# A change to a kernel

A Trainium2 kernel in raw Bass. Each change is traced through the code before it is run; then its result is given, and at the end why.

## The kernel

This version passes the check below. Parts that the changes do not touch are left out, as marked.

~~~python
from contextlib import ExitStack
import numpy as np
import concourse.bass as bass
from concourse import mybir
F32 = mybir.dt.float32
I32 = mybir.dt.int32
F32R = mybir.dt.float32r
BF16 = mybir.dt.bfloat16
ALU = mybir.AluOpType
ACT = mybir.ActivationFunctionType
AX_X = mybir.AxisListType.X
P = 128
# ... lines 13 to 20 left out
JV = E // P
REST = E - JV * P
COL = 8
J = -(-(JV + 1) // COL) * COL
PAIR = 2 * P
CELLS = NT * NT
CELL_CHUNKS = (E + CELLS * (P - 1)) // P
CELL_CHUNKS = -(-CELL_CHUNKS // 8) * 8
# ... lines 29 to 31 left out
SPARE = 2
SPAN = 512 // (CELLS + 1)
SPANS = -(-J // SPAN)
# ... lines 35 to 43 left out
EARLY = CELL_CHUNKS // TURN // COL
def at_least(eng, semaphore, value):
    if not isinstance(value, int) or value > 0:
        eng.wait_ge(semaphore, value)
def numbered(names):
    return {name: n for n, name in enumerate(names)}
def build_gnn(nc, x_in, src_in, dst_in, attr_in, w_in, w1_in, w_self, w_neigh, b0, gamma0, beta0,
              w1_1, b1_1, w2_1, b2_1, w1_2, b1_2, w2_2, b2_2, w_ih, w_hh, b_ih, b_hh,
              gamma2, beta2, mean2, var2, w_3, b_3, out):
    cell_rows = nc.dram_tensor("cell_rows", (P * (CELL_CHUNKS + SPARE), 4), F32, kind="Internal").ap()
# ... lines 54 to 62 left out
    c_dram = [nc.dram_tensor(f"c{k}", (P, D), F32, kind="Internal").ap() for k in range(3)]
    z_dram = nc.dram_tensor("z", (P, NT * D), F32, kind="Internal").ap()
    ys_dram = nc.dram_tensor("ys", (P, NT * D), F32, kind="Internal").ap()
    adj3_dram = nc.dram_tensor("adj3", (P, AW), F32, kind="Internal").ap()
    w1e_dram = nc.dram_tensor("wt_w1e", (P, D), F32, kind="Internal").ap()
    with ExitStack() as ctx:
        def sb(name, shape, dt=F32):
            return ctx.enter_context(nc.sbuf_tensor(name, shape, dt))
        def sem(name):
            return ctx.enter_context(nc.semaphore(name))
        def sb_under(name, shape, dt):
            with nc.sbuf_tensor(name, shape, dt) as tensor:
                return tensor
        low = sb_under("low", [P, 4 * D + 4 * P], F32R)
        hot_dst = low[:, 4 * D:].rearrange("p (c f) -> p c f", c=4)
        low_part = low[:, 0:4 * D].rearrange("p (c f) -> p c f", c=4)
        parts3 = sb_under("parts3", [P, 2 * NT * D + 4 * NT * P], F32R)
        h3 = parts3[:, 0:2 * NT * D].rearrange("p (a s f) -> p a s f", a=2, s=NT)
        a3 = parts3[:, 2 * NT * D:].rearrange("p (b a s d) -> p b a s d", b=2, a=2, s=NT)
        def sb_behind(words, name, shape, dt):
            with nc.sbuf_tensor(name + "_before", [P, words], F32):
                return sb_under(name, shape, dt)
        gru_low = [sb_behind(low.shape[1] + b * KT * D, f"gru_low{b}", [P, KT, D], F32R) for b in range(6)]
        over_rows = low.shape[1] + 6 * KT * D + 4 * D
        turned_parts = sb_behind(low.shape[1] + 6 * KT * D, "turned_parts", [P, 2, 2, KT, P], F32R)
        agg_low = sb_behind(2 * AW - 8 * D, "agg_low", [P, 2, KT, P], F32R)
        spare_high = sb_behind(over_rows, "spare_high", [P, 9, D], F32R)
        arena = sb("arena", [P, 2 * AW + 3 * NT * D])
        adj = arena[:, 0:2 * AW]
        matrices = arena[:, 0:3 * AW].rearrange("p (m f) -> p m f", m=3)
        nodes = arena[:, 2 * AW:].rearrange("p (a t d) -> p a t d", a=3, t=NT)
        xs = nodes[:, 0]
        h = nodes[:, 1]
        g = arena[:, 2 * AW + 2 * NT * D:]
        ws_high = sb_under("ws_high", [P, 2, KT, D], F32R)
        ws = sb("ws", [P, 2, KT, D])
        high = sb_under("high", [P, 4, D], F32R)
        tiles = sb("tiles", [P, 4, D])
        vec = sb("vec", [P, 3, D])
        free = sb("free", [P, 2 * D + 2 * P])
        cellm = free[:, 0:CELL_CHUNKS * 4].rearrange("p (c w) -> p c w", c=CELL_CHUNKS)
        pay1 = sb("pay1", [P, J, 4])
        idx1 = sb("idx1", [P, J], I32)
        idx2 = sb("idx2", [P, J], I32)
        pay2 = sb("pay2", [P, J, 2])
        ident = sb("ident", [P, P])
        iota1 = sb("iota1", [P, P])
        ones = sb("ones", [P, 1])
        stats = sb("stats", [P, 6])
        mv = sb("mv", [P, NT, 2])
        rstd = sb("rstd", [P, NT])
        one_mv = sb("one_mv", [P, 2])
        one_rstd = sb("one_rstd", [P, 1])
        deg = sb("deg", [P, 2 * NT])
        invc = sb("invc", [P, NT])
        dinv = sb("dinv", [P, NT])
        dmask = sb("dmask", [P, NT])
        tabf = sb("tabf", [P, 4])
# ... lines 121 to 128 stand in the diff
        B1 = CELLS + 1
        B2 = NT + 1
        O_PARTS = [0, 9, 18, 27, SPANS]
        BATCHES = [0, 2, 6, 14, 24, SPANS]
        scur = [0]
        def sort_part(words, dt=F32):
            a = adj[:, scur[0]:scur[0] + words]
            scur[0] += words
            return a if dt is F32 else a.bitcast(dt)
        oh1 = sort_part(B1 * J // 2, BF16).rearrange("p (j b) -> p j b", j=J)
        picked = sort_part(2 * SPAN * B1).rearrange("p (a j b) -> p a j b", a=2, j=SPAN)
        row_of = sort_part(SPANS * P // 2, BF16).rearrange("p (g m) -> p g m", g=SPANS)
        later = sort_part((P + SPANS) // 2 + 1, BF16)
        below = sort_part(P // 2, BF16)
        ones_b = sort_part(P // 2, BF16)
        base_b = sort_part(B1 + 1, BF16)
        base_hi, base_lo = base_b[:, 0:B1], base_b[:, B1 + 1:2 * B1 + 1]
        oh = sort_part(B2 * J // 2, BF16).rearrange("p (b j) -> p b j", b=B2)
        cs = sort_part(B2 * J // 2, BF16).rearrange("p (b j) -> p b j", b=B2)
        sel = sort_part(B2 * J)
        assert scur[0] <= 2 * AW
        xf = xs.rearrange("p t d -> p (t d)")
        cursor = [0]
        def temp(words, dt=F32):
            a = xf[:, cursor[0]:cursor[0] + words]
            cursor[0] += words
            return a if dt is F32 else a.bitcast(dt)
        srci, dsti = temp(J, I32), temp(J, I32)
        t_i = temp(J, I32)
        t_j = temp(J, I32)
        st_f, dt_f = temp(J), temp(J)
        cell_b = temp(J // 2).bitcast(BF16)
        dt_b = temp(J // 2).bitcast(BF16)
        wt_t, w1t_t = temp(J), temp(J)
        sum_a, sum_b = temp(J), temp(J)
        iob = temp(52).bitcast(BF16)
        iob_f = temp(J)
        tri = temp(P)
        onesq = temp(P)
        ptot = temp(B2)
        pcum = temp(B2)
        before = temp(B1)
        base_i = temp(B1, I32)
        base_t = temp(B1, I32)
        cnts = temp(B1)
        cnti = temp(B1, I32)
        nsup = temp(B1)
        endp = temp(B1)
        offs = temp(B1)
        pidx = temp(3)
        cmp_t = temp(B1)
        assert cursor[0] <= NT * D
        assert GROUP * P + GROUP // 2 * 3 * P <= arena.shape[1] - 3 * AW
        spare = arena[:, 3 * AW:]
        ohs = spare[:, 0:GROUP * P].rearrange("p (c s) -> p c s", c=GROUP)
        ohd_a = spare[:, GROUP * P:(GROUP + 12) * P].rearrange("p (c m d) -> p c m d", c=4, m=3)
        ohd_b = tiles[:].rearrange("p b f -> p (b f)")[:, 0:12 * P].rearrange("p (c m d) -> p c m d", c=4, m=3)
        deg_parts = spare[:, 0:2 * NT * P].rearrange("p (m t d) -> p m t d", m=2, t=NT)
# ... lines 187 to 196 left out
        y0 = tiles[:, 2:4]
        hT = tiles[:, 0:2].rearrange("p b (k n) -> p b k n", k=KT)
        g1 = g[:, 0:NT * DH].rearrange("p (t f) -> p t f", t=NT)
        x1 = g[:, NT * DH:2 * NT * DH].rearrange("p (t f) -> p t f", t=NT)
        a1 = tiles[:, 2, :].rearrange("p (b f) -> p b f", b=2)
        a1T = tiles[:, 3, :].rearrange("p (b k n) -> p b k n", b=2, k=2)
        y1 = tiles[:, 0:2]
        w1_front = vec[:, 0].rearrange("p (k f) -> p k f", k=2)
        w1_back = pay1[:].rearrange("p j w -> p (j w)")[:, 0:2 * DH].rearrange("p (k f) -> p k f", k=2)
# ... lines 206 to 214 left out
        rows = adj_part(GROUP * D).rearrange("p (c f) -> p c f", c=GROUP)
        erow = adj_part(GROUP * EW).rearrange("p (c f) -> p c f", c=GROUP)
        erow_far = ws[:, 1].rearrange("p k f -> p (k f)")[:, 0:GROUP * EW].rearrange("p (c f) -> p c f", c=GROUP)
        erowT = adj_part(4 * P).rearrange("p (c f) -> p c f", c=4)
        w1e_sb = adj_part(D)
        def edge_rows(k, n=1):
            bank = erow if k % WIDE < GROUP else erow_far
            return bank[:, k % GROUP:k % GROUP + n]
        def lows(k):
            return k - k // 4
        hot_far = free[:, 2 * D:2 * D + 2 * P].rearrange("p (c f) -> p c f", c=2)
        gates = rows[:, 0:4]
        h2T_high, h2T_low = turned_parts[:, 0], turned_parts[:, 1]
        w1h_high, w1h_low = gru_low[0], gru_low[1]
        hT_high = high[:, 0:2].rearrange("p b (k n) -> p b k n", k=KT)
        acur[0] = 2 * AW - 8 * D
        vec2_start = acur[0]
        vec2 = adj_part(8 * D).rearrange("p (v f) -> p v f", v=8)
        assert acur[0] <= 2 * CELLS * P
        at3 = gru_end + 6 * D
        assert at3 >= parts3.shape[1] and at3 + 2 * NT * P <= vec2_start
        adj_part3 = adj[:, at3:at3 + 2 * NT * P].rearrange("p (b s d) -> p b s d", b=2, s=NT)
        b1_v, bx_v, by_v, bz_v, bw_v, cr_v, cz_v, cn_v = (vec2[:, k] for k in range(8))
        sc_v, sh_v = free[:, 0:D], free[:, D:2 * D]
        mean_v = vec[:, 2]
        var_v = tiles[:, 0]
        one_more = vec[:, 0]
        ering_high = sb_under("ering_high", [P, 2, D], F32R)
        ering = sb("ering", [P, COL, EW])
        assert over_rows + 9 * D <= vec2_start and low.shape[1] == (KT + 1) * D
        gru_high = [[ws_high[:, 0, k] for k in range(KT)],
                    [spare_high[:, 2 + k] for k in range(KT)],
                    [spare_high[:, n] for n in (0, 1, 6, 7)],
                    [ws_high[:, 1, k] for k in range(KT)],
                    [low[:, k * D:(k + 1) * D] for k in range(KT)],
                    [low[:, KT * D:(KT + 1) * D], spare_high[:, 8], ering_high[:, 0], ering_high[:, 1]]]
        loaded = sem("loaded")
        ends_loaded = sem("ends_loaded")
        edges_loaded = sem("edges_loaded")
        iota_ready = sem("iota_ready")
        sort_const = sem("sort_const")
        hot1_ready = sem("hot1_ready")
        weights_copied = sem("weights_copied")
        base_ready = sem("base_ready")
        raw_loaded = [sem(f"raw_loaded{k}") for k in range(2)]
        wt_stored = [sem(f"wt_stored{k}") for k in range(2)]
        vec_loaded = sem("vec_loaded")
        const_ready = sem("const_ready")
        zero_ready = sem("zero_ready")
        zeroed = sem("zeroed")
        cells_zeroed = sem("cells_zeroed")
        step = sem("step")
        totals_ready = sem("totals_ready")
        order_ready = [sem(f"order_ready{k}") for k in range(2)]
        sorted_all = sem("sorted_all")
        vec_folded = sem("vec_folded")
        x1_ready = sem("x1_ready")
        square_ready, root_ready = sem("square_ready"), sem("root_ready")
        sums_clear = sem("sums_clear")
# ... lines 274 to 281 stand in the diff
        e_scattered = [sem(f"e_scattered{k}") for k in range(COL)]
        x_free = sem("x_free")
        src_distance, src_hot = sem("src_distance"), sem("src_hot")
        dst_hot, weighted = sem("dst_hot"), sem("weighted")
        block_done, block_added = sem("block_done"), sem("block_added")
        adj3_stored = [sem(f"adj3_stored{k}") for k in range(4)]
        adj3_loaded = [sem(f"adj3_loaded{k}") for k in range(2)]
        deg_ready, dinv_ready = sem("deg_ready"), sem("dinv_ready")
        w2_loaded, m_stored = sem("w2_loaded"), sem("m_stored")
        b2_loaded, b2_ready = sem("b2_loaded"), sem("b2_ready")
        xe_loaded = [sem(f"xe_loaded{k}") for k in range(NT)]
        he_ready = sem("he_ready")
        he_stored = [sem(f"he_stored{k}") for k in range(4)]
        ye_stored = [sem(f"ye_stored{k}") for k in range(2)]
        z_loaded = [sem(f"z_loaded{k}") for k in range(2)]
        norm_ready = sem("norm_ready")
        ys_loaded = [sem(f"ys_loaded{k}") for k in range(2)]
        y_used = sem("y_used")
        high3, low3 = sem("high3"), sem("low3")
        p_loaded, w3_loaded = sem("p_loaded"), sem("w3_loaded")
        h_ready = sem("h_ready")
        w_loaded, w2_there = sem("w_loaded"), sem("w2_there")
        p_stored = [sem(f"p_stored{k}") for k in range(2)]
        g_ready = sem("g_ready")
        rows_passed = sem("rows_passed")
        g_landed = [sem(f"g_landed{k}") for k in range(GROUP)]
        erow_landed = [sem(f"erow_landed{k}") for k in range(WIDE // 4)]
        turned, turned_read = sem("turned"), sem("turned_read")
        hot_distance = sem("hot_distance")
        edge_mm, msg_added, high_ready, msg_ready = sem("edge_mm"), sem("msg_added"), sem("high_ready"), sem("msg_ready")
        hot_ready, summed, sums_added = sem("hot_ready"), sem("summed"), sem("sums_added")
        gru_loaded = sem("gru_loaded")
        weight_high, weight_low = sem("weight_high"), sem("weight_low")
        p_high, p_low = sem("p_high"), sem("p_low")
        w3_high, w3_low, agg_low_ready = sem("w3_high"), sem("w3_low"), sem("agg_low_ready")
        part_turned, part_high, part_low = sem("part_turned"), sem("part_high"), sem("part_low")
        b1_loaded = sem("b1_loaded")
        w1e_loaded = sem("w1e_loaded")
        vec2_loaded = sem("vec2_loaded")
        gate_in, gate_out = sem("gate_in"), sem("gate_out")
        x_done = sem("x_done")
        stored = sem("stored")
        blocks = [("w1h", 0), ("hh0", 0), ("hh1", 1), ("hh2", 2), ("w3", 0), ("ih0", 0), ("ih1", 1), ("ih2", 2),
                  ("neigh", 0), ("self", 0)]
        PREFIX2_AFTER = 5
        DINV_AFTER = 1
        BN_AFTER = 4
        BEHIND = 3
        act_jobs = []
        for n, (name, third) in enumerate(blocks):
            act_jobs += [("w", n, k) for k in range(5 if n == 0 else KT)]
            if name[0:2] == "ih":
                act_jobs += [("m", third, k) for k in range(KT)] + [("c", third)]
        for t in range(NT + 1):
            act_jobs += ([("hsT", t)] if t < NT else []) + ([("zs", t - 1)] if t else [])
        h1_jobs = ["deg0", "deg1", ("h1T", 0)]
        for t in range(NT):
            h1_jobs += ([("h1T", t + 1)] if t + 1 < NT else []) + [("g1", t)]
# ... lines 340 to 343 left out
        dve_jobs = ["before", "total"] + [("slot", g) for g in range(SPANS)] + ["prefix2", "tables"] + [("ys", t) for t in range(NT)]
# ... lines 345 to 373 left out
        def e_bank(k):
            return pb[(2, 3, 6, 7)[k % 4]]
        block = ctx.enter_context(nc.Block())
        def store_weights(sp, n):
            sp.wait_ge(act_read, wj[n])
            if n == 0:
                sp.dma_start(w1e_dram, tiles[:, 0]).then_inc(wt_stored[0], 16)
            sp.dma_start(wt_dram[blocks[n][0]], ws[:, n % 2].rearrange("p k f -> p (k f)")).then_inc(wt_stored[n % 2], 16)
        @block.sync
        def _(sp):
            def column(dst, src1d, done):
                sp.dma_start(dst[:, 0:JV], src1d[0:JV * P].rearrange("(p j) -> p j", j=JV)).then_inc(done, 16)
                sp.dma_start(dst[0:REST, JV:JV + 1], src1d[JV * P:E].rearrange("(p j) -> p j", j=1)).then_inc(done, 16)
            sp.wait_ge(const_ready, 1)
            column(srci, src_in, ends_loaded)
            column(dsti, dst_in, ends_loaded)
            column(wt_t, w_in, edges_loaded)
            column(w1t_t, w1_in.rearrange("e a -> (e a)"), edges_loaded)
            sp.wait_ge(zero_ready, 1)
            zc = (CELL_CHUNKS + SPARE) * 4
            sp.dma_start(cell_rows.rearrange("(p c) w -> p (c w)", p=P), h.rearrange("p t d -> p (t d)")[:, 0:zc]).then_inc(cells_zeroed, 16)
            for k in range(KT):
                sp.dma_start(b2_col[:, k:k + 1], b2_2[k * P:(k + 1) * P].rearrange("(p a) -> p a", a=1)).then_inc(b2_loaded, 16)
            zd = (DST_CHUNKS + SPARE) * EW
            part = zd // 6
            dz = dst_rows.rearrange("(p c) w -> p (c w)", p=P)
            for k in range(6):
                sp.dma_start(dz[:, k * part:(k + 1) * part], h.rearrange("p t d -> p (t d)")[:, 0:part]).then_inc(zeroed, 16)
            for n, (name, third) in enumerate(blocks):
                if n >= 2:
                    sp.wait_ge(for_act, wj[n - 2])
                wide = DE + D if name == "w1h" else D
                raw = raw_src[name]
                sp.dma_start(wst[:, n % 2, :, 0:wide],
                             raw[third * D:(third + 1) * D, :].rearrange("(o p) f -> p o f", p=P)).then_inc(raw_loaded[n % 2], 16)
                if n == 3:
                    sp.wait_ge(zeroed, 16 * 6)
                    sp.dma_start(w2_raw, w2_2.rearrange("(o p) f -> p o f", p=P)).then_inc(w2_loaded, 16)
                if 1 <= n <= len(stored_blocks):
                    store_weights(sp, n - 1)
                if n == len(blocks) - 1:
                    sp.wait_ge(b2_ready, 1)
                    for k, v in enumerate((b0, gamma0, beta0)):
                        sp.dma_start(vec[:, k], v.rearrange("(a f) -> a f", a=1).to_broadcast([P, D])).then_inc(vec_loaded, 16)
                    sp.wait_ge(sorted_all, 1)
                    sp.wait_ge(x_free, 1)
                    for t in range(NT):
                        m = P if t + 1 < NT else LAST
                        sp.dma_start(xs[0:m, t], x_in[t * P:t * P + m, :]).then_inc(xe_loaded[t], 16)
                if blocks[n - 2][0][0:2] == "ih":
                    gate = blocks[n - 2][1]
                    sp.wait_ge(act_read, A[("c", gate)] + 1)
                    sp.dma_start(wt_dram[f"m{gate}"], m_out.rearrange("p k f -> p (k f)")).then_inc(m_stored, 16)
                    sp.dma_start(c_dram[gate], c_out).then_inc(m_stored, 16)
            for t in range(1, NT + 2):
                if t <= NT:
                    sp.wait_ge(act_read, A[("zs", t - 1)] + 1)
                    sp.dma_start(z_dram[:, (t - 1) * D:t * D], he[:, (t - 1) % 4]).then_inc(he_stored[(t - 1) % 4], 16)
# ... lines 432 to 441 stand in the diff
            for q in range(2):
                sp.dma_start(ering[:, 4 * q:4 * q + 4, 0:DE], edge_v[:, 4 * q:4 * q + 4, :]).then_inc(e_loaded[q], 16)
            sp.wait_ge(for_dve, V[("ys", NT - 1)] + 1)
            for k in range(4):
                sp.wait_ge(he_stored[k], 16 * ((NT + 3 - k) // 4))
            sp.dma_start(ws[:].rearrange("p b k f -> p (b k f)"), z_dram[:, 0:2 * KT * D]).then_inc(z_loaded[0], 16)
            sp.wait_ge(dve_read, V[("ys", NT - 1)] + 1)
            w1_parts = w1_1.rearrange("(k p) f -> p k f", p=P)
            sp.dma_start(w1_front, w1_parts[:, 0:2]).then_inc(w_loaded, 16)
            sp.dma_start(w1_back, w1_parts[:, 2:4]).then_inc(w_loaded, 16)
            turns = J // COL
            def edge_turn(i, last):
                for q in range(2):
                    for k in range(4 * q, 4 * q + 4):
                        sp.wait_ge(e_scattered[k], 16 * i)
                    if not last or q == 0:
                        sp.dma_start(ering[:, 4 * q:4 * q + 4, 0:DE],
                                     edge_v[:, bass.ds(COL * i + 4 * q, 4), :]).then_inc(e_loaded[q], 16)
                    else:
                        k = JV - COL * i
                        sp.dma_start(ering[:, 4:k, 0:DE], edge_v[:, COL * i + 4:JV, :]).then_inc(e_loaded[q], 16)
                        sp.dma_start(ering[0:REST, k, 0:DE], attr_in[JV * P:E, :]).then_inc(e_loaded[q], 16)
            for i in range(1, EARLY):
                edge_turn(i, False)
            sp.wait_ge(block_added, CELL_CHUNKS)
            edges3 = [0, NT * D, (NT + 2 * KT) * D, 2 * NT * D, AW]
            def store3(k):
                part3 = slice(edges3[k], edges3[k + 1])
                sp.dma_start(adj3_dram[:, part3], matrices[:, 2, part3]).then_inc(adj3_stored[k], 16)
            store3(2)
            store3(0)
            sp.wait_ge(adj3_stored[2], 16)
            sp.dma_start(hf[:, 2 * KT * D:], z_dram[:, 2 * KT * D:]).then_inc(z_loaded[1], 16)
            store3(3)
            store3(1)
            for k in range(2):
                sp.wait_ge(ye_stored[k], 16 * (NT // 2))
            sp.wait_ge(adj3_stored[0], 16)
            for t in range(NT - 1):
                sp.dma_start(xs[:, t], x_in[t * P:(t + 1) * P, :]).then_inc(xe_loaded[t], 16)
            edge_turn(EARLY, False)
            sp.wait_ge(x_free, 2)
            sp.dma_start(xs[0:LAST, NT - 1], x_in[(NT - 1) * P:N, :]).then_inc(xe_loaded[NT - 1], 16)
            with sp.Fori(EARLY + 1, turns - 1) as i:
                edge_turn(i, False)
            edge_turn(turns - 1, True)
            sp.wait_ge(wt_stored[0], 16 * 4)
            sp.wait_ge(wt_stored[1], 16 * 2)
            sp.wait_ge(m_stored, 16 * 6)
            sp.wait_ge(for_dve, V[("a1", NT - 1)] + 1)
            sp.dma_start(b1_v, b1_2.rearrange("(a f) -> a f", a=1).to_broadcast([P, D])).then_inc(b1_loaded, 16)
            for v, row in ((bx_v, b_ih[0:D]), (by_v, b_ih[D:2 * D]), (bz_v, b_ih[2 * D:3 * D]),
                           (bw_v, b_hh[2 * D:3 * D]), (sc_v, gamma2), (sh_v, beta2)):
                sp.dma_start(v, row.rearrange("(a f) -> a f", a=1).to_broadcast([P, D])).then_inc(vec2_loaded, 16)
            sp.dma_start(mean_v, mean2.rearrange("(a f) -> a f", a=1).to_broadcast([P, D])).then_inc(vec2_loaded, 16)
            for v, k in ((cr_v, 0), (cz_v, 1), (cn_v, 2)):
                sp.dma_start(v, c_dram[k]).then_inc(vec2_loaded, 16)
            sp.dma_start(w1e_sb, w1e_dram).then_inc(w1e_loaded, 16)
# ... lines 500 to 504 left out
            def rows_turn(i, n=WIDE, between=None):
                for q in range(n // 4):
                    at_least(sp, turned, WIDE * i + 4 * q - 12)
                    sp.sem_inc(rows_passed, 1)
                    at_least(sp, msg_added, WIDE * i + 4 * q - 12)
                    sp.sem_inc(rows_passed, 1)
                    at_least(sp, hot_ready, WIDE * i + 4 * q - 12)
                    sp.sem_inc(rows_passed, 1)
                    sp.dma_start(edge_rows(4 * q, 4), edge_t[:, bass.ds(WIDE * i + 4 * q, 4), :]).then_inc(erow_landed[q], 16)
                    if between:
                        between(q)
            for t in range(NT):
                if t == NT // 2:
                    for k in range(COL):
                        sp.wait_ge(e_scattered[k], 16 * turns)
                    rows_turn(0)
                sp.wait_ge(dve_read, V[("p2", t)] + 1)
                sp.dma_start(p_rows[t * P:(t + 1) * P, :], tiles[:, 2 + t % 2]).then_inc(p_stored[t % 2], 16)
            gru_flat = gru_w.rearrange("p b k f -> p (b k f)")
            def gru_piece(n):
                c = bass.ds(GRU_PIECE * n, GRU_PIECE)
                sp.dma_start(gru_flat[:, c], gru_dram[:, c]).then_inc(gru_loaded, 16)
            whole = DST_CHUNKS // WIDE
            first_pieces = GRU_PIECES - 4 * (whole - 1)
            for n in range(first_pieces):
                gru_piece(n)
            with sp.Fori(1, whole) as i:
                rows_turn(i, WIDE, lambda q: gru_piece(4 * i + q + (first_pieces - 4)))
            rows_turn(whole, DST_CHUNKS % WIDE)
            sp.wait_ge(vec_folded, 1)
            sp.dma_start(vec[:, 2], b_3.rearrange("(a f) -> a f", a=1).to_broadcast([P, D])).then_inc(vec_loaded, 16)
            sp.wait_ge(for_dve, V[("hn", NT - 1)] + 1)
            def load_adj3(t):
                sp.dma_start(adj_part3[:, t % 2], adj3_dram.rearrange("p (t s d) -> p t s d", t=NT, s=NT)[:, t]
                             ).then_inc(adj3_loaded[t % 2], 16)
            load_adj3(0)
            load_adj3(1)
            sp.dma_start(ws[:, 0].rearrange("p k f -> p (k f)"), wt_dram["w3"]).then_inc(w3_loaded, 16)
            for t in range(2, NT):
                sp.wait_ge(low3, PARTS3[("matrix", t - 2)] + 1)
                load_adj3(t)
            for t in range(NT):
                n = P if t + 1 < NT else LAST
                sp.wait_ge(x_done, t + 1)
                sp.dma_start(out[t * P:t * P + n, :], xs[0:n, t]).then_inc(stored, 16)
            sp.wait_ge(stored, 16 * NT)
        @block.gpsimd
        def _(pool):
            def passed():
                pool.sem_inc(pool_passed, 1)
            nc.gpsimd.memset(srci, 0)
            nc.gpsimd.memset(dsti, NT * P)
            nc.gpsimd.memset(wt_t, 0.0)
            nc.gpsimd.memset(w1t_t, 0.0).then_inc(const_ready, 1)
            nc.gpsimd.iota(iob_f, [[1, J]], base=0, channel_multiplier=0,
                           allow_small_or_imprecise_dtypes=True)
            nc.gpsimd.iota(pidx, [[P, 3]], base=0, channel_multiplier=1,
                           allow_small_or_imprecise_dtypes=True).then_inc(iota_ready, 1)
            nc.gpsimd.memset(ident[:], 1.0).then_inc(const_ready, 1)
            nc.gpsimd.memset(tri, 1.0).then_inc(const_ready, 1)
            pool.wait_ge(const_ready, 3)
            nc.gpsimd.affine_select(out=ident[:], in_=ident[:], compare_op=ALU.is_equal, fill=0.0, base=0,
                                    pattern=[[1, P]], channel_multiplier=-1).then_inc(const_ready, 1)
            nc.gpsimd.affine_select(out=tri, in_=tri, compare_op=ALU.is_gt, fill=0.0, base=0,
                                    pattern=[[1, P]], channel_multiplier=-1).then_inc(const_ready, 1)
            nc.gpsimd.iota(iota1[:], [[1, P]], base=1, channel_multiplier=0,
                           allow_small_or_imprecise_dtypes=True).then_inc(const_ready, 1)
            nc.gpsimd.memset(onesq, 1.0).then_inc(const_ready, 1)
            nc.gpsimd.memset(ones[:], 1.0).then_inc(const_ready, 1)
            pool.wait_ge(cells_zeroed, 16)
# ... lines 575 to 608 stand in the diff
            turns = J // COL
            nc.gpsimd.memset(ering[:, :, DE + 2:EW], 0.0).then_inc(e_ready, 1)
            def prepare_edges(i, q):
                for k in range(4 * q, 4 * q + 4):
                    at_least(pool, e_scattered[k], 16 * i)
                passed()
                c = bass.ds(COL * i + 4 * q, 4)
                nc.gpsimd.tensor_copy(ering[:, 4 * q:4 * q + 4, DE:DE + 2], pay2[:, c, :]).then_inc(e_ready, 1)
                nc.gpsimd.tensor_copy(gidx[:, 4 * q:4 * q + 4], idx2[:, c]).then_inc(edges_indexed, 1)
            def edges_there(i, q, last=False):
                pool.wait_ge(e_loaded[q], 16 * i + (32 if last and q else 16))
                passed()
                pool.wait_ge(e_ready, 2 * i + q + 2)
                passed()
                pool.wait_ge(edges_indexed, 2 * i + q + 1)
                passed()
            def scatter_column(k):
                nc.gpsimd.indirect_dma_start(dst_rows[:, :], bass.IndirectOffsetOnAxis(gidx[:, k:k + 1], 0),
                                             ering[:, k, :], None).then_inc(e_scattered[k], 16)
            def weights_turn(i, with_column=None):
                for q in range(TURN // 2):
                    pool.wait_ge(dst_hot, TURN * i + 2 * q + 2)
                    hot = ohd(2 * q, 2)
                    nc.gpsimd.tensor_tensor(hot[:, :, 1:3], hot[:, :, 0:1].to_broadcast([P, 2, 2, P]),
                                            cellm[:, bass.ds(TURN * i + 2 * q, 2), 2:4].unsqueeze(3).to_broadcast([P, 2, 2, P]),
                                            ALU.mult).then_inc(weighted, 1)
                    if q == 1 and with_column is not None:
                        scatter_column(with_column)
            def weights_and_edges(i):
                for k in range(COL):
                    if k % 4 == 0:
                        prepare_edges(i, k // 4)
                        edges_there(i, k // 4)
                    weights_turn(COL * i + k, k)
            pool.wait_ge(cells_loaded, 16)
            for i in range(EARLY):
                weights_and_edges(i)
            for i in range(COL * EARLY, CELL_CHUNKS // TURN):
                weights_turn(i)
            def scatter_edges(i, q, last=False):
                prepare_edges(i, q)
                edges_there(i, q, last)
                for k in range(4 * q, 4 * q + 4):
                    scatter_column(k)
            with pool.Fori(EARLY, turns - 1) as i:
                scatter_edges(i, 0)
                scatter_edges(i, 1)
            scatter_edges(turns - 1, 0)
            scatter_edges(turns - 1, 1, True)
            pool.wait_ge(h_ready, 2 * NT)
            nc.gpsimd.memset(g, 0.0).then_inc(sums_clear, 1)
            for k in range(2):
                pool.wait_ge(p_stored[k], 16 * (NT // 2))
            def gather_turn(i, n=WIDE):
                for k in range(n):
                    if k % 4 == 0:
                        pool.wait_ge(erow_landed[k // 4], 16 * i + 16)
                        passed()
                    if k % 2 == 0:
                        at_least(pool, summed, WIDE * i + k - 6)
                        passed()
                    nc.gpsimd.indirect_dma_start(rows[:, k % GROUP, :], None, p_rows[:, :],
                                                 bass.IndirectOffsetOnAxis(edge_rows(k).bitcast(I32)[:, 0, DE:DE + 1], 0)
                                                 ).then_inc(g_landed[k % GROUP], 16)
            gather_turn(0)
            with pool.Fori(1, DST_CHUNKS // WIDE) as i:
# ... lines 675 to 677 left out
        def _(act):
# ... lines 679 to 686 left out
            nc.scalar.copy(pay1[:, :, 2], wt_t)
            nc.scalar.copy(pay1[:, :, 3], w1t_t).then_inc(weights_copied, 1)
            for n in range(len(blocks)):
# ... lines 690 to 699 left out
                if n == 0:
                    copy_job(("w", 0, 4), tiles[:, 0])
# ... lines 702 to 710 left out
            def one_hot_sources():
                def turn(i):
                    for q in range(TURN // 2):
                        at_least(act, block_done, TURN * i + 2 * q - 6)
                        for k in (2 * q, 2 * q + 1):
                            ins = nc.scalar.activation(ohs[:, k], iota1[:], ACT.Abs,
                                                       bias=cellm[:, bass.ds(TURN * i + k, 1), 0:1].rearrange("p a w -> p (a w)"))
# ... lines 718 to 722 left out
                with act.Fori(1, CELL_CHUNKS // TURN) as i:
# ... lines 724 to 811 left out
            def turned_copy(c, k):
                act.wait_ge(turned, c + 1)
                at_least(act, edge_mm, c - 3)
                nc.scalar.copy(erowT[:, k % 4], pb[k % 2][:, 0:P]).then_inc(turned_read, 1)
            def relu(c, k):
                act.wait_ge(msg_added, c + 1)
                at_least(act, summed, c - 3)
                row = rows[:, k % GROUP]
                nc.scalar.activation(row if k % 4 == WHOLE else high[:, k % 4], row, ACT.Relu).then_inc(high_ready, 1)
            def hot(c, k):
                act.wait_ge(turned, c + 1)
                nc.scalar.activation(hot_far[:, k % 2], iota1[:], ACT.Abs, bias=edge_rows(k)[:, 0, DE + 1:DE + 2]).then_inc(hot_distance, 1)
                at_least(act, summed, c - 3)
# ... lines 825 to 830 left out
            def turn(i, n, last):
                for k in range(n):
                    c = WIDE * i + k
                    if not last or k + 4 < n:
                        turned_copy(c + 4, k + 4)
                    if not last or k + 1 < n:
# ... lines 837 to 839 left out
            with act.Fori(1, DST_CHUNKS // WIDE) as i:
# ... lines 841 to 901 left out
        def _(pe):
            def to_act(job):
                at_least(pe, act_read, A[job] - 3)
                return act_bank(job)
            def to_dve(job):
                at_least(pe, dve_read, V[job] - 3)
# ... lines 908 to 918 left out
            def linear(job, parts, wide):
                b, done = (to_dve(job), for_dve) if job in V else (to_act(job), for_act)
                n = sum(x.shape[1] for x, _ in parts)
# ... lines 922 to 935 left out
            def columns(g):
                return min(SPAN, J - SPAN * g)
            def hot_span(g, n):
                return oh1[:, SPAN * g:SPAN * g + n].rearrange("p j b -> p (j b)")
            def count_span(g):
                n = columns(g) * B1
                for job, left in (("before", later[:, SPANS - 1 - g:SPANS - 1 - g + P]), ("total", ones_b)):
                    ins = nc.tensor.matmul(dve_bank(job)[:, 0:n], left, hot_span(g, columns(g)), start=g == 0, stop=g == SPANS - 1)
                    if g == SPANS - 1:
# ... lines 945 to 962 left out
            for n in range(len(blocks)):
                if n <= len(stored_blocks):
                    for g in range(4 * n, 4 * n + 4 if n < len(stored_blocks) else SPANS):
# ... lines 966 to 988 left out
            def build_blocks():
                def turn(i):
                    for k in range(TURN):
                        at_least(pe, block_added, TURN * i + k - 3)
# ... lines 993 to 998 left out
                with pe.Fori(1, CELL_CHUNKS // TURN) as i:
# ... lines 1000 to 1096 left out
            def t_edges(i, k):
                c = WIDE * i + k
                pe.wait_ge(erow_landed[k // 4], 16 * i + 16)
                at_least(pe, turned_read, c - 1)
                nc.tensor.transpose(pb[k % 2][:, 0:P], edge_rows(k)[:, 0, 0:DE], ident[:]).then_inc(turned, 1)
            def m_edges(i, k):
                c = WIDE * i + k
                pe.wait_ge(turned_read, c + 1)
                at_least(pe, msg_added, c - 3)
                nc.tensor.matmul(e_bank(k)[:], erowT[:, k % 4], w1e_sb, start=True, stop=True).then_inc(edge_mm, 1)
            def s_edges(i, k):
# ... lines 1108 to 1114 left out
                if k % 2 == 0:
                    at_least(pe, sums_added, WIDE // 2 * i + k // 2 - 1)
# ... lines 1117 to 1126 left out
            def turn(i, n, first, last):
                for k in range(n):
                    if not last or k + 4 < n:
                        t_edges(i + (k + 4) // WIDE, (k + 4) % WIDE)
                    if not last or k + 3 < n:
                        m_edges(i + (k + 3) // WIDE, (k + 3) % WIDE)
                    if not (first and k == 0):
# ... lines 1134 to 1136 left out
            with pe.Fori(1, turns) as i:
# ... lines 1138 to 1155 left out
            def three_products(t, job, parts, b, first, last):
                bank = to_dve((job, t)) if first else dve_bank((job, t))
                for k in range(KT):
# ... lines 1159 to 1161 left out
                    nc.tensor.matmul(bank[:], parts[0][:, k], high_w, start=first and k == 0, stop=False)
                    nc.tensor.matmul(bank[:], parts[0][:, k], low_w, start=False, stop=False)
                    ins = nc.tensor.matmul(bank[:], parts[1][:, k], high_w, start=False, stop=last and k == KT - 1)
                if last:
# ... lines 1166 to 1178 left out
            def sum_rows3(t, rows_of, first, last):
                b = to_dve(("agg3", t)) if first else dve_bank(("agg3", t))
                pe.wait_ge(low3, PARTS3[("matrix", t)] + 1)
                for k in rows_of:
                    if t == 0:
                        pe.wait_ge(low3, PARTS3[("row", k)] + 1)
                    for left, right in ((0, 0), (0, 1), (1, 0)):
                        ins = nc.tensor.matmul(b[:], a3[:, t % 2, left, k], h3[:, right, k],
                                               start=first and k == rows_of[0] and left + right == 0,
                                               stop=last and k == rows_of[-1] and left == 1)
                if last:
# ... lines 1190 to 1192 left out
            def turn3(t):
                pe.wait_ge(dve_read, V[("agg3", t)] + 1)
                turn_tile(("agg3T", t), tiles[:, 2 + t % 2])
# ... lines 1196 to 1210 left out
        def _(dve):
# ... lines 1212 to 1225 left out
            vts(later[:, 0:SPANS + P], iob_f[:, 0:SPANS + P], float(SPANS), None, ALU.is_ge)
# ... lines 1227 to 1233 left out
            for q in range(len(O_PARTS) - 1):
                c = slice(SPAN * O_PARTS[q], min(SPAN * O_PARTS[q + 1], J))
# ... lines 1236 to 1238 left out
            vts(row_of, iob_f[:, 0:SPANS].unsqueeze(2).to_broadcast([P, SPANS, P]), pidx[:, 0:1], None, ALU.is_equal)
# ... lines 1240 to 1244 left out
            vts(pay1[:, :, 0], st_f, 1.0, -1.0, ALU.add, ALU.mult)
            link(vts(pay1[:, :, 1], dt_f, 1.0, None, ALU.add))
            def whole(b):
                return b[:, 0:SPAN * B1].rearrange("p (j b) -> p b j", j=SPAN)
            dve.wait_ge(for_dve, V["before"] + 1)
            nc.vector.tensor_reduce(before, whole(dve_bank("before")), AX_X, ALU.add).then_inc(dve_read, 1)
# ... lines 1251 to 1266 left out
            for n in range(len(BATCHES) - 1):
                c = slice(SPAN * BATCHES[n], min(SPAN * BATCHES[n + 1], J))
                for span in range(BATCHES[n], BATCHES[n + 1]):
                    k = min(SPAN, J - SPAN * span)
                    dve.wait_ge(for_dve, V[("slot", span)] + 1)
                    vtt(picked[:, span % 2, 0:k], dve_bank(("slot", span))[:, 0:k * B1].rearrange("p (j b) -> p j b", j=k),
                        oh1[:, SPAN * span:SPAN * span + k], ALU.mult).then_inc(dve_read, 1)
                    dve.wait_ge(dve_read, V[("slot", span)] + 1)
                    link(nc.vector.tensor_reduce(sum_a[:, SPAN * span:SPAN * span + k], picked[:, span % 2, 0:k], AX_X, ALU.add))
# ... lines 1276 to 1281 left out
                nc.vector.tensor_copy(idx1[:, c], sum_a[:, c]).then_inc(order_ready[0], 1)
# ... lines 1283 to 1288 left out
            nc.vector.tensor_copy(pay2[:].bitcast(I32)[:, :, 0], srci)
            link(vts(pay2[:, :, 1], dt_f, 1.0, -1.0, ALU.add, ALU.mult))
            def places(buckets, bucket_of, chunks, unit, job, idx, tab_cols, width, ready):
                ohb, csb = oh[:, 0:buckets], cs[:, 0:buckets]
                link(vtt(ohb, iob[:, 0:buckets].unsqueeze(2).to_broadcast([P, buckets, J]),
                         bucket_of.unsqueeze(1).to_broadcast([P, buckets, J]), ALU.is_equal))
# ... lines 1295 to 1297 left out
                link(nc.vector.tensor_copy(pcum[:, 0:buckets], csb[:, :, J - 1]))
# ... lines 1299 to 1318 left out
                for lo in range(0, J, width):
# ... lines 1320 to 1335 left out
            places(B2, dt_b, DST_CHUNKS, PAIR, "prefix2", idx2, [3], J, order_ready[1])
# ... lines 1337 to 1389 left out
            def hot(i, k):
                vtt(ohd(k % TURN, 1)[:, :, 0], counting.unsqueeze(1),
                    cellm[:, bass.ds(2 * TURN * i + k, 1), 1:2].to_broadcast([P, 1, P]), ALU.is_equal).then_inc(dst_hot, 1)
            def table_values(table, last):
                _, values = nc.values_load_multi_w_load_instructions(
                    table, engines=[mybir.EngineType.DVE], min_val=0, max_val=last,
                    skip_runtime_bounds_check_because="the table's entries are counts, cut to the last place by a minimum")
                return values
            def add_block(i, k, at):
                n = 2 * TURN * i + k
                dve.wait_ge(block_done, n + 1)
                at_least(dve, block_added, n)
                cell = matrices[:, :, bass.ds(at, P)]
                vtt(cell, pb[k % 4][:, 0:3 * P].rearrange("p (m d) -> p m d", m=3), cell, ALU.add).then_inc(block_added, 1)
            def turn(i, last):
                at = table_values(cell_at[0:1, bass.ds(2 * TURN * i, 2 * TURN)], (CELLS - 1) * P)
                for k in range(2 * TURN):
                    add_block(i, k, at[k])
                    if not last or k < TURN:
# ... lines 1409 to 1417 left out
            with dve.Fori(1, turns - 1) as i:
# ... lines 1419 to 1505 left out
            for t in range(NT):
# ... lines 1507 to 1510 left out
                read(("p2", t), lambda b: vtt(tiles[:, 2 + t % 2], b[:], b1_v, ALU.add))
# ... lines 1512 to 1535 left out
            def add_sums(i, q):
                n = WIDE // 2 * i + q
                at = table_values(dst_at[0:1, bass.ds(n, 1)], (NT - 1) * D)[0]
                dve.wait_ge(summed, 2 * n + 2)
                at_least(dve, sums_added, n)
                tile = g[:, bass.ds(at, D)]
                vtt(tile, pb[4 + q % 2][:], tile, ALU.add).then_inc(sums_added, 1)
            def turn(i, n, first, last):
                pairs = WIDE // 2
                for k in range(n):
                    if not last or k + 2 < n:
                        message(i + (k + 2) // WIDE, (k + 2) % WIDE)
                    if not last or k + 1 < n:
                        low(i + (k + 1) // WIDE, (k + 1) % WIDE)
                    if k % 2 == 1 and not (first and k == 1):
                        add_sums(i if k > 1 else i - 1, (k // 2 - 1) % pairs)
                if last:
# ... lines 1553 to 1558 left out
            with dve.Fori(1, turns) as i:
# ... lines 1560 to 1580 left out
            for t in range(NT):
                r, z, n, m = (gates[:, k] for k in range(4))
                count = deg[:, t:t + 1]
                rest = xs[:, t]
                def without_gates():
                    link(vtt(m, h[:, t], one_more, ALU.mult))
                    link(vtt(rest, rest, m, ALU.add))
                    link(vtt(rest, rest, sh_v, ALU.add))
# ... lines 1589 to 1614 left out
                link(vtt(rest, rest, n, ALU.add))
# ... lines 1616 to 1622 left out
            def sum3(t):
                if t >= 2:
                    dve.wait_ge(for_act, A[("agg3T", t - 2)] + 1)
                read(("agg3", t), lambda b: nc.vector.tensor_copy(tiles[:, 2 + t % 2], b[:]))
# ... lines 1627 to 1666 left out
~~~

## The check

Each version is built for the chip and then run in the instruction-level simulator with its race detector on. The run must end, and the outputs must be finite and agree with the reference within bounds. A version can fail by a data race, a semaphore race, a deadlock, NaN or inf, wrong values, a read of memory that it has not written, or a refusal by the build. The simulator fills memory that was never written with NaN and refuses most reads of bytes that still belong to an earlier tile.

## Change 1, to the kernel above

~~~diff
--- before.py
+++ after.py
@@ -121,8 +121,7 @@
         places_at = sb("places_at", [1, CELL_CHUNKS + DST_PAIRS], I32)
         cell_at = places_at[:, 0:CELL_CHUNKS]
         dst_at = places_at[:, CELL_CHUNKS:]
-        gidx = sb("gidx", [P, 2 * SPAN], I32)
-        cring = tiles[:, 3, 0:2 * SPAN * 4].rearrange("p (a c w) -> p a c w", a=2, c=SPAN)
+        gidx = sb("gidx", [P, COL], I32)
         pb = [ctx.enter_context(nc.psum_tensor(f"pb{n}", [P, 512], F32)) for n in range(8)]
         adj3 = adj.rearrange("p (m c d) -> p m c d", m=2, c=CELLS)
         wst = g[:, 0:2 * KT * 640].rearrange("p (b k f) -> p b k f", b=2, k=KT)
@@ -274,8 +273,8 @@
         for_act, act_read = sem("for_act"), sem("act_read")
         for_dve, dve_read = sem("for_dve"), sem("dve_read")
         pool_passed = sem("pool_passed")
-        c_scattered = [[sem(f"c_scattered{a}_{k}") for k in range(SPAN)] for a in range(2)]
-        cells_indexed, edges_indexed = sem("cells_indexed"), sem("edges_indexed")
+        c_scattered = [sem(f"c_scattered{a}") for a in range(2)]
+        edges_indexed = sem("edges_indexed")
         cells_loaded = sem("cells_loaded")
         e_loaded = [sem(f"e_loaded{k}") for k in range(2)]
         e_ready = sem("e_ready")
@@ -432,10 +431,8 @@
                 if t >= 2:
                     sp.wait_ge(dve_read, V[("ys", t - 2)] + 1)
                     sp.dma_start(ys_dram[:, (t - 2) * D:(t - 1) * D], ye[:, t % 2]).then_inc(ye_stored[t % 2], 16)
-            for a in range(2):
-                for k in range(SPAN):
-                    full = a == 0 or k < J - SPAN * (SPANS - 1)
-                    sp.wait_ge(c_scattered[a][k], 16 * (SPANS // 2 - (not full)))
+            sp.wait_ge(c_scattered[0], 16 * SPAN * (SPANS // 2))
+            sp.wait_ge(c_scattered[1], 16 * (J - SPAN * (SPANS // 2)))
             sp.dma_start(free[:, 0:CELL_CHUNKS * 4],
                          cell_rows.rearrange("(p c) w -> p (c w)", p=P)[:, 0:CELL_CHUNKS * 4]).then_inc(cells_loaded, 16)
             edge_v = attr_in[0:JV * P, :].rearrange("(p j) f -> p j f", j=JV)
@@ -575,34 +572,16 @@
             passed()
             pool.wait_ge(weights_copied, 1)
             passed()
-            def index_span(i, a, n=SPAN):
-                for k in range(n):
-                    at_least(pool, c_scattered[a][k], 16 * i)
-                passed()
-                c = bass.ds(SPAN * (2 * i + a), n)
-                nc.gpsimd.tensor_copy(cring[:, a, 0:n], pay1[:, c, :])
-                nc.gpsimd.tensor_copy(gidx[:, SPAN * a:SPAN * a + n], idx1[:, c]).then_inc(cells_indexed, 1)
-            def scatter_span(i, a, prepare_next, n=SPAN):
-                pool.wait_ge(cells_indexed, 2 * i + a + 1)
-                passed()
-                for k in range(n):
-                    nc.gpsimd.indirect_dma_start(cell_rows[:, :], bass.IndirectOffsetOnAxis(gidx[:, SPAN * a + k:SPAN * a + k + 1], 0),
-                                                 cring[:, a, k], None).then_inc(c_scattered[a][k], 16)
-                if prepare_next:
-                    prepare_next()
-            rest = J - SPAN * (SPANS - 1)
+            def scatter_span(span):
+                at_least(pool, c_scattered[span % 2], 16 * SPAN * (span // 2))
+                for j in range(SPAN * span, min(SPAN * span + SPAN, J)):
+                    nc.gpsimd.indirect_dma_start(cell_rows[:, :], bass.IndirectOffsetOnAxis(idx1[:, j:j + 1], 0),
+                                                 pay1[:, j], None).then_inc(c_scattered[span % 2], 16)
             for n in range(len(BATCHES) - 1):
-                first, last = BATCHES[n] // 2, BATCHES[n + 1] // 2 - 1
-                final = n == len(BATCHES) - 2
                 pool.wait_ge(order_ready[0], n + 1)
                 passed()
-                index_span(first, 0)
-                if last > first:
-                    with pool.Fori(first, last) as i:
-                        scatter_span(i, 0, lambda: index_span(i, 1))
-                        scatter_span(i, 1, lambda: index_span(i + 1, 0))
-                scatter_span(last, 0, lambda: index_span(last, 1, rest if final else SPAN))
-                scatter_span(last, 1, None, rest if final else SPAN)
+                for span in range(BATCHES[n], BATCHES[n + 1]):
+                    scatter_span(span)
             pool.wait_ge(order_ready[1], 1)
             passed()
             pool.wait_ge(zeroed, 16 * 6)
~~~

### Trace

1. The hunks, in order.
 - `gidx` shrinks from `[P, 2 * SPAN]` to `[P, COL]`, and `cring` in `tiles[:, 3]` goes.
 - The nested list `c_scattered[a][k]` becomes two semaphores, one per span parity. `cells_indexed` goes and `edges_indexed` stays.
 - SP waits for two totals before it loads `cell_rows`.
 - On Pool, `index_span`, the old `scatter_span` and the `Fori` go. An unrolled `scatter_span(span)` issues indirect DMAs straight from `pay1[:, j]` and `idx1[:, j:j+1]`.

2. Numbers. E, NT and D are not printed. `w1_front` makes D = 2·DH and the four K parts make KT = 4, so D = 512. `hf[:, 2 * KT * D:]` must be non-empty and NT is halved throughout, so NT is even and above 8. `iob = temp(52)` holds 104 bf16 values for B1 buckets, which fits NT = 10: CELLS = 100, B1 = 101, SPAN = 512 // 101 = 5. `O_PARTS` needs SPANS above 27, and `iob_f[:, 0:SPANS + P]` needs SPANS + 128 ≤ J. J = 160 with SPANS = 32 fits both and serves as the example.

3. Does `gidx` still cover its remaining users? The edge code writes `gidx[:, 4 * q:4 * q + 4]` for q = 0, 1 and reads `gidx[:, k:k + 1]` for k from 0 to 7. Eight columns are exactly COL. The removed ring was the only user above that, so the access stays in bounds.

4. Who writes the new source bytes? `pay1[:, :, 0]` and `pay1[:, :, 1]` are written on DVE by the two `vts` lines before any batch. `pay1[:, :, 2]` and `[:, :, 3]` come from ACT, and the second copy raises `weights_copied`, which Pool waits for just before this block. `idx1[:, c]` is written per batch and carries `.then_inc(order_ready[0], 1)`.
 - DVE's `pay1` writes precede that increment. The last one goes through `link`, whose body is left out. The removed Pool copy read the same bytes behind the same waits, so the ordering handed to Pool is unchanged. What differs is that a DMA now reads them, issued after `pool.wait_ge(order_ready[0], n + 1)` and `passed()`.

5. Do batches and spans match? Batch 0 is spans 0 and 1, columns 0 to 9; DVE's slice is `SPAN * 0` to `SPAN * 2` = 10. Batch 2 is spans 6 to 13, columns 30 to 69, against DVE's slice 30 to 70. The last batch is spans 24 to 31, columns 120 to 159, against DVE's 120 to `min(160, J)`. Each column is scattered once and only after its own batch is counted. While Pool's DMAs read batch n, DVE writes batch n+1 in other columns of `idx1`.

6. Semaphore values. Span 0: the wait value is 0, `at_least` skips it, five DMAs add 80 to `c_scattered[0]`. Span 1 does the same on `c_scattered[1]`. Span 2 waits for 80 on semaphore 0. Span 14 waits for 16·5·7 = 560. Span 31 waits for 16·5·15 = 1200 on semaphore 1.
 - Could a wait be met by the wrong increments? The Trainium skill's DMA page warns that two DMAs in flight on one semaphore let a later one's early increments fill an earlier one's count. That needs a wait value below the sum of everything issued. At span 2 exactly five DMAs have been issued on semaphore 0, totalling 80, and the next five come only behind the wait. The value is reachable only when all five are complete. The same equality holds at 560 and 1200, so partial increments cannot substitute for one another.

7. SP's totals. Even spans: 16 of them, all full, giving 16·5·16 = 1280, which is `16 * SPAN * (SPANS // 2)`. Odd spans cover the other J − 80 = 80 columns: 1280, the second wait. The removed code gave the short span to a = 1, which makes SPANS even, so a short last span is odd and `J - SPAN * (SPANS // 2)` still counts its columns. Both waits equal the final totals exactly: neither is early, neither is unreachable.

8. What was ordered by the removed waits? `cells_indexed` ordered Pool's copies before the DMA that read `cring` and `gidx`. Neither source exists now. The wait on each column's own scatter protected ring reuse; with sources that are not reused during this phase there is nothing to protect, and the parity wait only bounds DMAs in flight to two spans, ten columns. That is also the depth of the old two-bank ring.

9. Who overwrites `pay1` or `idx1` later, now that DMAs read them longer? `w1_back` is a view of `pay1` and is loaded by SP with `sp.dma_start(w1_back, ...)`. That stands after the two `c_scattered` waits in SP's order, so every scatter has finished reading. `pay2` and `idx2` are separate tensors. No later write of `idx1` is printed; the left-out view definitions cannot be judged.

10. `passed()` follows most Pool waits, but not the new `at_least`. Does the DMA behind it need more? The wait stands ahead of the DMA on the issuing engine, and the DMA page says semaphore waits happen on the issuing sequencer before dispatch. The data waits before it (`order_ready[0]`, `weights_copied`) keep their `passed()`. The bare wait guards only counts, so no data access hangs on it.

11. Destinations. `cell_rows` is zeroed, and `pool.wait_ge(cells_zeroed, 16)` still stands above. Scatters overlapped each other before in the same table, up to ten deep, with the same indices and the same `[P, 4]` payload. SP's read of `cell_rows` comes behind step 7's totals.

12. Operands: `pay1[:, j]` is `[P, 4]` F32 like `cring[:, a, k]`, and `idx1[:, j:j + 1]` is `[P, 1]` I32 like the old offset. SBUF and the semaphore count both shrink. `tiles[:, 3]` loses a user, so it gains no conflict. Python-side, no printed line still names `cring`, `cells_indexed` or `rest` of this block; DVE's `rest` is its own local.

13. Deadlock? Pool waits only for its own earlier DMAs and for DVE's batches, as before, and DVE's batch loop waits for nothing from the scatters in its printed lines.

14. Weighing. The riskiest new access is the DMA reading `pay1` while `w1_back` later shares its bytes; SP's exact totals in front of that load close it. The shared semaphore is closed by waits equal to everything issued. What remains open is the missing `passed()` and unseen lines. The forecast is a pass.

Verdict before the run: it passes the check (chance of passing: 87 in 100).

### Result

The version passed the check. It also gave the right result on a Trainium2 chip.

## Why change 1 passed

A near version failed with a semaphore race:

~~~text
SemaphoreRace: Pool (I-593) waits for semaphore $136 c_scattered4 >= 16, which can be met by Pool (I-573) (incremented it to 16) and also by Pool (I-588) (incremented it to 32): on hardware the wait may pass after either.
~~~

From that version to this one:

~~~diff
--- before.py
+++ after.py
@@ -274,5 +274,5 @@
         for_dve, dve_read = sem("for_dve"), sem("dve_read")
         pool_passed = sem("pool_passed")
-        c_scattered = [sem(f"c_scattered{k}") for k in range(SPAN)]
+        c_scattered = [sem(f"c_scattered{a}") for a in range(2)]
         edges_indexed = sem("edges_indexed")
         cells_loaded = sem("cells_loaded")
@@ -432,6 +432,6 @@
                     sp.wait_ge(dve_read, V[("ys", t - 2)] + 1)
                     sp.dma_start(ys_dram[:, (t - 2) * D:(t - 1) * D], ye[:, t % 2]).then_inc(ye_stored[t % 2], 16)
-            for k in range(SPAN):
-                sp.wait_ge(c_scattered[k], 16 * (SPANS if k < J - SPAN * (SPANS - 1) else SPANS - 1))
+            sp.wait_ge(c_scattered[0], 16 * SPAN * (SPANS // 2))
+            sp.wait_ge(c_scattered[1], 16 * (J - SPAN * (SPANS // 2)))
             sp.dma_start(free[:, 0:CELL_CHUNKS * 4],
                          cell_rows.rearrange("(p c) w -> p (c w)", p=P)[:, 0:CELL_CHUNKS * 4]).then_inc(cells_loaded, 16)
@@ -574,10 +574,8 @@
             passed()
             def scatter_span(span):
-                if span >= 2:
-                    pool.wait_ge(c_scattered[SPAN - 1], 16 * (span - 1))
-                for k in range(min(SPAN, J - SPAN * span)):
-                    j = SPAN * span + k
+                at_least(pool, c_scattered[span % 2], 16 * SPAN * (span // 2))
+                for j in range(SPAN * span, min(SPAN * span + SPAN, J)):
                     nc.gpsimd.indirect_dma_start(cell_rows[:, :], bass.IndirectOffsetOnAxis(idx1[:, j:j + 1], 0),
-                                                 pay1[:, j], None).then_inc(c_scattered[k], 16)
+                                                 pay1[:, j], None).then_inc(c_scattered[span % 2], 16)
             for n in range(len(BATCHES) - 1):
                 pool.wait_ge(order_ready[0], n + 1)
~~~

The weakest place is the throttle in `scatter_span`, because several DMAs in flight now share a semaphore. The rule comes from the Trainium skill's DMA page: when DMAs in flight share a semaphore, a later one's increments can fill an earlier one's count, so a wait is sound where its value needs every increment issued so far, or where each issued increment that it does not count is ordered after those that it counts.

The near version breaks this. Before span 2 it waits for `16 * (span - 1)` = 16 on `c_scattered[SPAN - 1]`, printed as `c_scattered4`. Spans 0 and 1 have each issued a DMA on it, 32 in all. The message names exactly these two: Pool I-573 took it to 16, I-588 to 32, and the wait at I-593 can be met by either.

Here `c_scattered[span % 2]` and `16 * SPAN * (span // 2)` keep the odd span's increments off the even span's semaphore. With SPAN = 5, span 2 waits for 80, all that span 0 can post. Span 3 waits for 80, all that span 1 can post. The next five on that semaphore are issued only behind the wait. SP's two waits also equal the full totals.

The sources need no ring: `pay1` and `idx1` are complete for a batch once Pool has passed its waits for `weights_copied` and `order_ready[0]`, and the load of `w1_back` into `pay1` follows SP's total waits.

The trace in hindsight. The forecast was right. Step 6 decided it: 80, 560 and 1200 recount as all increments issued so far on the waited semaphore. Step 7 closes the totals and step 9 the reuse of `pay1` by `w1_back`.



SPAN = 5 was inferred in step 2, and the name `c_scattered4` for index `SPAN - 1` confirms it. J = 160 and SPANS = 32 stayed an example; they are not printed. Step 4 rested on the left-out body of `link`, step 9 on left-out views, step 13 on left-out lines of DVE's loop.

The pass settles for the simulator the doubt about the missing `passed()` after the new wait; the result given for the chip was right as well.

To carry over. When a change makes several in-flight DMAs share a semaphore, check at each wait that its value equals everything issued on that semaphore up to there, or that the issued increments it does not count are ordered after those it counts; otherwise a lower value can be met by a later DMA's increments. Check too that nothing rewrites the DMA's source before the DMA has finished reading it; a wait that needs all of that DMA's increments shows this.
